# A change to a kernel

A Trainium2 kernel in raw Bass. Each change is traced through the code before it is run; then its result is given, and at the end why.

## The inputs

The reference program's inputs, by name, type and shape:

~~~text
x: float32 [32, 64, 128]
ctx_1024: float32 [32, 1601, 128]
L0_xattn_qkv_w: float32 [384, 128]
L0_xattn_qkv_b: float32 [384]
L0_xattn_sa_out_w: float32 [128, 128]
L0_xattn_sa_out_b: float32 [128]
L0_xattn_in_proj_w: float32 [384, 128]
L0_xattn_in_proj_b: float32 [384]
L0_xattn_mha_out_w: float32 [128, 128]
L0_xattn_mha_out_b: float32 [128]
L0_xattn_lin1_w: float32 [512, 128]
L0_xattn_lin1_b: float32 [512]
L0_xattn_lin2_w: float32 [128, 512]
L0_xattn_lin2_b: float32 [128]
L0_xattn_ln1_g: float32 [128]
L0_xattn_ln1_b: float32 [128]
L0_xattn_ln2_g: float32 [128]
L0_xattn_ln2_b: float32 [128]
L0_xattn_ln3_g: float32 [128]
L0_xattn_ln3_b: float32 [128]
L0_attn_wq: float32 [128, 128]
L0_attn_w_down: float32 [128, 64]
L0_attn_wk_up: float32 [64, 128]
L0_attn_wv_up: float32 [64, 128]
L0_attn_wo: float32 [128, 128]
L0_ffn_gate_weight: float32 [32, 128]
L0_ffn_e_score_correction_bias: float32 [32]
L0_ffn_experts_gate_up: float32 [32, 128, 128]
L0_ffn_experts_down: float32 [32, 128, 64]
L0_ffn_shared_gate_w: float32 [128, 128]
L0_ffn_shared_up_w: float32 [128, 128]
L0_ffn_shared_down_w: float32 [128, 128]
L1_xattn_W_Q: float32 [128, 128]
L1_xattn_b_Q: float32 [128]
L1_xattn_W_K: float32 [128, 128]
L1_xattn_b_K: float32 [128]
L1_xattn_W_V: float32 [128, 128]
L1_xattn_b_V: float32 [128]
L1_xattn_W_O: float32 [128, 128]
L1_xattn_b_O: float32 [128]
L1_attn_Wq: float32 [128, 128]
L1_attn_bq: float32 [128]
L1_attn_Wk: float32 [128, 128]
L1_attn_bk: float32 [128]
L1_attn_Wv: float32 [128, 128]
L1_attn_bv: float32 [128]
L1_attn_Wo: float32 [128, 128]
L1_attn_bo: float32 [128]
L1_attn_Ws1: float32 [128, 64]
L1_attn_bs1: float32 [64]
L1_attn_Ws2: float32 [64, 1]
L1_attn_bs2: float32 [1]
L1_ffn_W_in: float32 [2040, 128]
L1_ffn_b_in: float32 [2040]
L1_ffn_W_out: float32 [128, 2040]
~~~

## The kernel

This version passes the check below. Parts that the changes do not touch are left out, as marked.

~~~python
from contextlib import ExitStack
import numpy as np
import concourse.bass as bass
from concourse import mybir
ALU = mybir.AluOpType
ACT = mybir.ActivationFunctionType
AX = mybir.AxisListType
F32 = mybir.dt.float32
BF16 = mybir.dt.bfloat16
B, S, D, NK = 32, 64, 128, 1601
N = B * S
CH = 512
NC = N // CH
# ... lines 14 to 18 left out
TREES, NODES, INNER, LEAVES = 8, 255, 127, 128
FF = 512
SEL_K = 16
RAW = 96
ROWS = 98
HALF = 50
PAD = 9
TILE = 128
KTILES = [(t * TILE, min(TILE, NK - t * TILE)) for t in range(-(-NK // TILE))]
BIG = 3e38
SLOTS = 4
ORDERS = {
    16: ("M0 K0 H0 K1 S0 H1 M1 P-1 K2 K3 S1 H2 H3 V0 M2 V1 S2 M3 P0 M4 S3 P1 M5 S4 M6 P2 S5 M7 P3 M8 S6 "
         "P4 M9 S7 M10 P5 S8 M11 P6 M12 S9 P7 M13 S10 M14 P8 M15 S11 P9 P10 S12 V2 V3 R0 P11 "),
    8: ("K0 K1 P-1 H0 K2 H1 H2 K3 V0 H3 S0 M0 M1 V1 M2 M3 S1 S2 M4 M5 M6 P0 P1 M7 M8 S3 M9 S4 M10 P2 M11 M12 V2 M13 "
        "S5 M14 S6 M15 V3 P3 P4 P5 R0 ")}
class Attention:
    def __init__(self, name, heads, cross, masked=False, values_k=D):
        self.name, self.H, self.cross, self.masked, self.values_k = name, heads, cross, masked, values_k
        self.d = D // heads
        self.hg = heads // 4
        self.W = heads * S
        per = 32 // (self.d + 1)
        sizes = [2] * 8 if heads == 16 else [1] * 8
        assert max(sizes) <= per
# ... lines 44 to 62 left out
        self.halved = heads == 16
        self.early = cross and heads == 16
        self.parts = 2 if self.halved else 1
# ... lines 66 to 70 left out
        if cross:
            self.score_banks, self.sum_bank, self.work_banks = (3, 3, 4) if self.halved else (4, 4, 3)
            self.stacks = 8 if self.halved else 6
            self.order = [(t[0], int(t[1:])) for t in ORDERS[heads].split()]
            self.opening = [("S", 0)] + [job for job in self.order if job != ("S", 0)]
            self.number_jobs()
            self.late = sum(1 for kind, j in self.order if kind == "P" and j < 0)
    def columns(self, head):
        return (head // 2 % 2 * 8 + head // 4 * 2 + head % 2) * S if self.halved else head * S
    def products(self):
        return [(r, i, quad, h0 + i, v0 + i * (self.d + 1) + h0 // 2 * PAD, r * S)
                for r in range(2) for i in range(self.pair) for gr, quad, h0, nh, v0, oc in self.groups if gr == r]
    def number_jobs(self):
        self.job_at, self.filled, self.freed, self.owner = {}, {}, {}, []
        count = {"act": 0, "dve": 0}
        def emptied(job, by):
            count[by] += 1
            self.freed[job][by] = count[by]
        def number(*job):
            if job[0] < B:
                self.job_at[job] = range(len(self.owner), len(self.owner) + self.banks_of(job))
                self.owner += [job] * self.banks_of(job)
                self.filled[job] = len(self.job_at)
                self.freed[job] = {}
                for by in self.emptied_by(job):
                    if by == "act" or job[1] != "K":
                        emptied(job, by)
        if self.early:
            for kind, j in PROLOGUE:
                if kind in "KMR":
                    number(1 if kind == "K" else 0, kind, j)
                if kind == "H":
                    emptied((1, "K", j), "dve")
# ... lines 104 to 110 left out
            for kind, j in self.order:
                if kind in AHEAD:
                    number(b + AHEAD[kind], kind, j)
                if kind == "H" and b + 2 < B:
                    emptied((b + 2, "K", j), "dve")
        self.total = dict(count)
    def banks_of(self, job):
        return 2 if job[1] == "M" and self.halved else 1
    def emptied_by(self, job):
        return {"K": ["act", "dve"], "V": ["act"], "M": ["dve"], "R": ["act", "dve"] if self.halved else ["act"]}[job[1]]
    def banks(self, job):
        first = 8 - self.work_banks
        return sorted(first + at % self.work_banks for at in self.job_at[job])
    def emptied_before(self, job):
        need = {}
        for at in self.job_at[job]:
            if at >= self.work_banks:
                for by, n in self.freed[self.owner[at - self.work_banks]].items():
                    need[by] = max(need.get(by, 0), n)
        return need
AHEAD = {"M": 1, "R": 1, "V": 1, "K": 2}
PROLOGUE = [(t[0], int(t[1:])) for t in (
    "M0 a2 M1 a3 M2 b2 M3 b3 M4 c2 M5 c3 K0 M6 H0 d2 K1 M7 d3 H1 K2 M8 H2 K3 M9 H3 v0 M10 M11 M12 M13 w0 M14 M15 R0").split()]
XA0 = Attention("xa0", 8, True)
SA0 = Attention("sa0", 16, False, masked=True, values_k=64)
XA1 = Attention("xa1", 16, True)
SA1 = Attention("sa1", 16, False, masked=True)
W_PARTS = [("mean", 1), ("centre", D), ("ones", D), ("c_q", D), ("c_k", D), ("c_v", D), ("c_o", D), ("c_wq", D), ("bias", 64),
           ("m_sel", 8), ("quad", 4), ("ident", D), ("xa0_k", D),
           ("xa0_v", XA0.NV), ("xa0_vb", XA0.NV), ("xa0_o", 2 * D), ("xa0_den", 2 * D + 64),
           ("lin1", FF), ("lin2", FF), ("rope", 2 * S), ("sa0_q", 2 * D), ("down", 64), ("sa0_k", 2 * D),
# ... lines 142 to 152 left out
B_PARTS = [("ident16", D), ("tree", INNER + LEAVES + 1), ("hm2", 2), ("hm4", 4), ("krow", S), ("qrow", S)]
# ... lines 154 to 157 left out
B_COLS = _o
# ... lines 159 to 162 left out
def kernel_body(nc, xT, ctxT, wpack, bpack, experts, picks, trees, outT):
# ... lines 164 to 166 left out
    with ctx:
# ... lines 168 to 170 left out
        def sem(name):
            if name not in sems:
                sems[name] = ctx.enter_context(nc.semaphore(name))
            return sems[name]
        ps = ctx.enter_context(nc.psum_tensor("ps", [128, 8, 512], F32))
        W = sb("W", [128, W_COLS], F32)
        WB = sb("WB", [128, B_COLS], BF16)
        X = sb("X", [128, N], F32)
# ... lines 179 to 191 left out
        V = sb("V", [128, 2, len(KTILES), 144], F32)
# ... lines 193 to 198 left out
        MX = sb("MX", [128, 2, 32], F32)
# ... lines 200 to 205 left out
        DEC = sb("DEC", [128, 2, CH], BF16)
        NSB = sb("NSB", [B, 2, S], BF16)
        def w(name, a=0, b=None, rows=128):
            o, n = W_AT[name]
            return W[0:rows, o + a:o + (n if b is None else b)]
        def wb(name, rows=128):
            o, n = B_AT[name]
            return WB[0:rows, o:o + n]
        def bias(name, rows=128):
            o = W_AT["bias"][0] + BIAS_AT[name]
            return W[0:rows, o:o + 1]
        def ck(t, c):
            return t[:, c * CH:(c + 1) * CH]
        def hi_bank(c):
            return ps[:, 4 + c, :]
        def lo_bank(c):
            return ps[:, c, :]
        def spread(role, eng, call, c, ready, bank=hi_bank):
            spread_s = sem("spread")
            if role == "pe":
                eng.wait_ge(*ready)
                for i in range(4):
                    mm = nc.tensor.matmul(bank(c)[:, i * 128:(i + 1) * 128],
                                          COL[:, 4 * c + i:4 * c + i + 1].broadcast_to([128, 128]), w("ident"),
                                          start=True, stop=True)
                mm.then_inc(spread_s, 1)
            return spread_s, NC * call + 1
        def layernorm(role, eng, call, src, dst, ready, gain=None, shift=None, banks_ready=None, step=None, c=None, bank=None):
# ... lines 234 to 237 left out
            first = NC * rows + 1
            lo, hi = (bank, bank) if bank is not None else (lo_bank, hi_bank)
            def pe_centre(c):
                if ready is not None:
                    eng.wait_ge(ready[0], ready[1] + c)
                nc.tensor.matmul(lo(c), w("centre"), ck(src, c), start=True, stop=True).then_inc(mean_s, 1)
            def pe_variance(c):
                eng.wait_ge(sq_s, n + c + 1)
                if bank is not None:
# ... lines 247 to 269 left out
            def dve_scale(c):
                eng.wait_ge(xc_s, n + c + 1)
                eng.wait_ge(sem("spread"), first + c)
                if gain is None:
# ... lines 274 to 277 left out
            if step is not None:
# ... lines 279 to 281 left out
                if step in by_role.get(role, {}):
                    by_role[role][step](c)
                return out_s, n + 1
            if role == "pe":
                pe_centre(0)
                pe_centre(1)
                if banks_ready is not None:
# ... lines 289 to 298 left out
            if role == "act":
# ... lines 300 to 308 left out
                if gain is not None:
# ... lines 310 to 333 left out
        def split_halves(role, eng, call, done, stacked, kind, h, by_act=(), by_sp=None):
# ... lines 335 to 349 left out
        def stack_queries(eng, name, first, begin, end):
            cols = slice(first * CH, (first + 2) * CH)
            for i, (g, h, part) in enumerate((g, h, part) for g in range(4) for h in range(2) for part in range(2)):
                row, c0 = 64 * h, 32 * g + 16 * h
                if begin <= i < end:
                    if part == 0:
                        eng.dma_start(QS[row:row + 32, g, cols],
                                      HLQ[c0:c0 + 16, 0:1, cols].broadcast_to([16, 2, 2 * CH])).then_inc(sem(name), 16)
                    else:
                        eng.dma_start(QS[row + 34:row + 50, g, cols], HLQ[c0:c0 + 16, 1, cols]).then_inc(sem(name), 16)
        def project_split(role, eng, call, weights, bname, ready, parts, bank=lo_bank, chunks=range(NC), at=None, free=None):
            pe_s, hi_s, lo_s = sem("proj_sum"), sem("proj_hi"), sem("proj_lo")
            for c in chunks:
                n = at(c) if at else call * NC + c
                if role == "pe":
# ... lines 365 to 367 left out
                    nc.tensor.matmul(bank(c), weights, ck(T, c), start=True, stop=True).then_inc(pe_s, 1)
                if role == "act":
                    eng.wait_ge(pe_s, n + 1)
                    nc.scalar.activation(ck(parts[:, 0, :], c), bank(c), ACT.Identity,
                                         bias=bias(bname)).then_inc(hi_s, 1)
                if role == "dve":
                    eng.wait_ge(hi_s, n + 1)
                    nc.vector.scalar_tensor_tensor(ck(parts[:, 1, :], c), bank(c), bias(bname), ck(parts[:, 0, :], c),
# ... lines 376 to 392 left out
        def cross_attention(role, eng, att, part, bname, inputs_ready=None, banks_ready=None, step=None):
# ... lines 394 to 397 left out
            freed = {"act": sem("cross_freed_act"), "dve": sem("cross_freed_dve")}
            filled = sem(f"{t}_filled")
# ... lines 400 to 402 left out
            past = 1 if att is XA1 else 0
            items = B * past
# ... lines 405 to 420 left out
            def lowered(b):
                return sem("cross_low"), items + b + 1
# ... lines 423 to 426 left out
            def work(job):
                banks = att.banks(job)
                return ps[:, banks[0], :] if len(banks) == 1 else ps[:, banks[0]:banks[1] + 1:banks[1] - banks[0], :]
            def banks_free(job):
                for by, count in att.emptied_before(job).items():
                    eng.wait_ge(freed[by], XA0.total[by] * past + count)
            def emptied(job, by):
                return freed[by], XA0.total[by] * past + att.freed[job][by]
            def filled_with(job):
                return filled, att.filled[job]
            def unit(b, x):
                return b * NE + x
            def score_bank(b, x, i):
                return ps[:, (2 * unit(b, x) + i) % att.score_banks, :]
            def score_banks(b, x):
                first, last = sorted((2 * unit(b, x) + i) % att.score_banks for i in range(2))
                return ps[:, first:last + 1:last - first, :]
# ... lines 444 to 447 left out
            def pe_keys(b, j):
# ... lines 449 to 459 left out
                mm.then_inc(filled, 1)
            def pe_values(b, j):
# ... lines 462 to 471 left out
                mm.then_inc(filled, 1)
            early_filled, early_act, early_dve = (sem(f"early_{k}") for k in ("filled", "act", "dve"))
            def early_bank(j):
                return ps[:, 6 + j % 2, :]
            def pe_early_keys(j):
                c0, n = att.kchunks[j]
                if j == 0:
                    eng.wait_ge(sem("weights_lo"), 2 * past + 2)
                    eng.wait_ge(*lowered(0))
                    eng.wait_ge(sem("proj_lo"), NC + 2)
# ... lines 482 to 511 left out
            def pe_maxima(b, j):
                job = (b, "M", j)
                g, c0, n = att.mjobs[j]
                if j == 0:
                    eng.wait_ge(qbuilt, items + b + 1)
# ... lines 517 to 519 left out
                if att.halved:
# ... lines 521 to 527 left out
                mm.then_inc(filled, 1)
            def pe_shift_rows(b, j):
                job = (b, "R", j)
                if j == 0:
                    eng.wait_ge(negm, items + b + 1)
                banks_free(job)
                for g in range(4):
                    for h in range(2) if att.halved else (None,):
                        unit_at, row = (g, 96) if h is None else (2 * g + h, 32 + 64 * h)
                        mm = nc.tensor.matmul(work(job)[row:row + 2, g * 128:(g + 1) * 128], MH[:, b % 2, unit_at, :],
                                              wb("ident16"), start=True, stop=True, tile_position=(0, row))
                mm.then_inc(filled, 1)
            def pe_scores(b, x):
                if x == 0:
                    if att.early and b == 0:
                        eng.wait_ge(sem("proj_lo"), 2 * NC)
                    for by in att.freed[(b, "R", 0)]:
                        eng.wait_ge(*emptied((b, "R", 0), by))
                if unit(b, x):
                    if att.halved:
                        eng.wait_ge(*scored(b, x - 1, 1))
                    elif unit(b, x) > 1:
                        eng.wait_ge(*scored(b, x - 2, 1))
                for ti, tile in enumerate(att.exps[x]):
                    k0, n = att.tiles[tile]
                    for g in range(4):
                        if att.halved:
                            for h in range(2):
                                mm = nc.tensor.matmul(score_bank(b, x, h)[0:n, g * 128:(g + 1) * 128], KST[half[h], b % 3, g, k0:k0 + n],
                                                      QW[half[h], b % 3, g * 128:(g + 1) * 128], start=True, stop=True,
                                                      tile_position=(64 * h, 0))
                        else:
                            mm = nc.tensor.matmul(score_bank(b, x, ti)[0:n, g * 128:(g + 1) * 128], KST[0:ROWS, b % 3, g, k0:k0 + n],
                                                  QW[0:ROWS, b % 3, g * 128:(g + 1) * 128], start=True, stop=True)
                mm.then_inc(scores, 1)
            def pe_product(b, x):
                if x == 0:
# ... lines 565 to 568 left out
                    if b:
                        eng.wait_ge(oev, items + b)
# ... lines 571 to 573 left out
                for ti, tile in enumerate(att.exps[x]):
                    _, n = att.tiles[tile]
                    for r, quad, h0, nh, v0, oc in att.groups:
                        m = nh * (att.d + 1)
                        mm = nc.tensor.matmul(
# ... lines 579 to 581 left out
                            skip_group_check=True, tile_position=(0, 32 * quad))
                mm.then_inc(pv, 1)
            def pe_value_bias():
                for r, quad, h0, nh, v0, oc in att.groups:
                    m = nh * (att.d + 1)
                    mm = nc.tensor.matmul(ps[32 * quad:32 * quad + m, SUM, r:r + 1], w(f"{t}_vb", v0, v0 + m),
                                          w("mean", 0, 1), start=True, stop=True, skip_group_check=True,
# ... lines 589 to 596 left out
            def act_exp(b, x):
                n = att.tiles[att.exps[x][0]][1]
                banks = len(att.exps[x]) * att.W // 512
# ... lines 600 to 602 left out
                if att.halved:
                    for i in range(2):
                        nc.scalar.activation(Pb[0:n, buffer(b, x), i * 512:(i + 1) * 512], score_bank(b, x, i)[0:n, :],
                                             ACT.Exp, scale=att.scale).then_inc(exps, 1)
                else:
                    nc.scalar.activation(Pb[0:n, buffer(b, x), 0:banks * 512].rearrange("p (a c) -> p a c", a=banks),
                                         score_banks(b, x)[0:n, 0:banks, :], ACT.Exp, scale=att.scale).then_inc(exps, 1)
            def act_keys(b, j):
# ... lines 611 to 616 left out
                nc.scalar.activation(keys(b)[:, 0, c0:c0 + n], work(job)[:, 0:n], ACT.Identity, bias=bias(f"bk{t[-1]}")
                                     ).then_inc(freed["act"], 1)
            def act_values(b, j):
# ... lines 620 to 623 left out
                evict_values(b, j, work(job), freed["act"])
            def evict_values(b, j, bank, done):
                ts = att.vjobs[j]
                n = att.tiles[ts[0]][1]
                nc.scalar.activation(
                    V[0:n, b % 2, ts[0]:ts[0] + len(ts), 0:att.NV].rearrange("p t (h e) -> p t h e", h=att.H)[:, :, :, 0:att.d],
                    bank[0:n, 0:len(ts) * D].rearrange("p (t h e) -> p t h e", t=len(ts), h=att.H),
# ... lines 631 to 639 left out
            def pool_own(b):
# ... lines 641 to 645 left out
                eng.wait_ge(oev, items + b + 1)
# ... lines 647 to 650 left out
            def act_shift_rows(b):
                job = (b, "R", 0)
                eng.wait_ge(*filled_with(job))
                row = 32 if att.halved else 96
                nc.scalar.activation(QW[row:row + 2, b % 3, :], work(job)[row:row + 2, :], ACT.Copy).then_inc(freed["act"], 1)
            def dve_keys_low(b, j):
                job = (b, "K", j)
                c0, n = att.kchunks[j]
                eng.wait_ge(*emptied(job, "act"))
                nc.vector.scalar_tensor_tensor(keys(b)[:, 1, c0:c0 + n], work(job)[:, 0:n], bias(f"bk{t[-1]}"),
                                               keys(b)[:, 0, c0:c0 + n], ALU.add, ALU.subtract).then_inc(freed["dve"], 1)
            def dve_maxima(b, j):
                job = (b, "M", j)
                g, c0, n = att.mjobs[j]
                eng.wait_ge(*filled_with(job))
                if j == 0 and b >= 2:
                    eng.wait_ge(negm, items + b - 1)
                first, last = att.banks(job)[0], att.banks(job)[-1]
                if last - first > 1:
                    nc.vector.reduce_max(MX[:, b % 2, 2 * j:2 * j + 1], ps[:, first, 0:n], AX.X)
                    nc.vector.reduce_max(MX[:, b % 2, 2 * j + 1:2 * j + 2], ps[:, last, 0:n], AX.X).then_inc(freed["dve"], 1)
                elif att.halved:
                    nc.vector.reduce_max(MX[:, b % 2, 2 * j:2 * j + 2], work(job)[:, :, 0:n], AX.X).then_inc(freed["dve"], 1)
                else:
                    nc.vector.reduce_max(MX[:, b % 2, j:j + 1], work(job)[:, 0:n], AX.X).then_inc(freed["dve"], 1)
            def dve_shift(b):
                eng.wait_ge(*emptied((b, "M", len(att.mjobs) - 1), "dve"))
                top = MG[:, b % 2, 0:att.units]
                if att.halved:
                    nc.vector.reduce_max(top.rearrange("p (g h) -> p g h", h=2),
                                         MX[:, b % 2, :].rearrange("p (g c h) -> p g h c", g=4, h=2), AX.X).then_inc(mx, 1)
                else:
                    nc.vector.reduce_max(top, MX[:, b % 2, 0:16].rearrange("p (g c) -> p g c", g=4), AX.X).then_inc(mx, 1)
                eng.wait_ge(mx, 2 * items + 2 * b + 1)
# ... lines 685 to 687 left out
                eng.wait_ge(mx, 2 * items + 2 * b + 2)
                nc.vector.scalar_tensor_tensor(MH[:, b % 2, 0:att.units, 1], top, -1.0, MH[:, b % 2, 0:att.units, 0],
                                               ALU.mult, ALU.subtract).then_inc(negm, 1)
            def dve_shift_rows(b):
                job = (b, "R", 0)
                eng.wait_ge(*filled_with(job))
                nc.vector.tensor_copy(QW[96:98, b % 3, :], work(job)[96:98, :]).then_inc(freed["dve"], 1)
            def pool_queries(b):
                if b >= 3:
                    eng.wait_ge(scores, units + (b - 2) * NE)
                if b:
                    eng.wait_ge(qbuilt, items + b)
                rows = 64 + HALF if att.halved else RAW
                mask = HM[0:rows, :] if att.halved else wb("hm2", rows=rows)
# ... lines 702 to 709 left out
            def sp_context(b):
                if b == 2:
                    eng.wait_ge(sem("proj_sum"), NC * (past + 1))
                elif att.early and b == 3:
# ... lines 714 to 717 left out
            def sp_stack(b, begin=0, end=16):
# ... lines 719 to 725 left out
                if att.halved:
# ... lines 727 to 750 left out
            if part == "first":
# ... lines 752 to 761 left out
            def late_steps(kind, c):
                def bank(c):
                    return ps[:, c - 2, :]
                if kind in "abc":
                    layernorm(role, eng, 6, X, T, None, step={"a": "centre", "b": "variance", "c": "spread"}[kind], c=c, bank=bank)
                else:
                    project_split(role, eng, 1, w("xa1_q"), "bq1", (sem("ln_out"), 6 * NC + 1), HLQ, bank, (c,))
            if role == "pe":
                eng.wait_ge(sem("ones_set"), 2 + past)
                if att.early:
                    eng.wait_ge(early_act, 8)
                    eng.wait_ge(early_dve, 4)
                    for kind, j in PROLOGUE:
                        if kind == "M":
                            pe_maxima(0, j)
                        if kind == "K":
                            pe_keys(1, j)
                        if kind == "R":
                            pe_shift_rows(0, 0)
                        if kind == "v":
                            eng.wait_ge(ready, past + 1)
                            pe_value_bias()
                        if kind == "w":
                            pe_value_bias_out()
                        if kind in "abcd":
                            late_steps(kind, j)
                else:
                    eng.wait_ge(ready, past + 1)
                    pe_value_bias()
                    for j in range(4):
                        pe_values(0, j)
                    pe_value_bias_out()
                    for j in range(4):
                        pe_keys(1, j)
                    for j in range(len(att.mjobs)):
                        pe_maxima(0, j)
                    pe_shift_rows(0, 0)
                for b in range(B):
                    for kind, j in att.order if b else att.opening:
                        if kind == "S":
                            pe_scores(b, j)
                        if kind == "P" and j >= 0:
                            pe_product(b, j)
                        if kind == "P" and j < 0 and b:
                            pe_product(b - 1, NE + j)
                        if kind == "M" and b + 1 < B:
                            pe_maxima(b + 1, j)
# ... lines 809 to 816 left out
            if role == "act":
# ... lines 818 to 833 left out
                for b in range(B):
                    for kind, j in att.order if b else att.opening:
                        if kind == "S":
                            act_exp(b, j)
                        if kind == "P" and j == -1 and b:
# ... lines 839 to 846 left out
            if role == "dve":
# ... lines 848 to 879 left out
                for b in range(B):
                    for kind, j in att.order if b else att.opening:
# ... lines 882 to 885 left out
                        if kind == "R" and att.halved and b + 1 < B:
# ... lines 887 to 889 left out
            if role == "pool":
# ... lines 891 to 908 left out
                for b in range(B):
                    if b + 3 < B:
                        pool_context_low(b + 3)
                    for kind, j in att.order:
# ... lines 913 to 916 left out
                        if kind == "P" and j == -1 and b and att.pair == 2:
# ... lines 918 to 920 left out
            if role == "sp":
# ... lines 922 to 925 left out
                if att.early:
                    eng.wait_ge(sem("proj_lo"), 2 * NC)
# ... lines 928 to 936 left out
        def self_attention(role, eng, att, q_stacked, k_stacked, src, banks_ready, between=None):
            pairs, kk, rows = B // 2, att.values_k, HALF + 1
            past = 1 if att is SA1 else 0
            Oall = ABO[:, 0:B * att.NO].rearrange("p (b o) -> p b o", b=B)
            filled, mx, negm, qbuilt = (sem(f"self_{k}") for k in ("filled", "mx", "negm", "qbuilt"))
            scores, exps, pv, oev, ready = (sem(f"self_{k}") for k in ("scores", "exps", "pv", "oev", "ready"))
            freed = {"act": sem("self_freed_act"), "dve": sem("self_freed_dve")}
            before = pairs * past
            mask_rows = (sem("mask_rows"), 16 * (4 + 4 * past))
            half = [slice(64 * h, 64 * h + rows) for h in range(2)]
            owner, filled_at, emptied_at, count = [], {}, {}, {"act": 0, "dve": 0}
            emptied_by = {"V": {"dve": 1}, "M": {"dve": 1}, "R": {"act": 1, "dve": 1}}
            first = [("V", 0, 0), ("M", 0, 0), ("M", 0, 1), ("M", 1, 0), ("M", 1, 1), ("R", 0, 0), ("R", 0, 1),
# ... lines 950 to 952 left out
            for job in first + later:
                if job[1] < pairs:
                    owner.append(job)
                    filled_at[job] = len(owner)
                    by_job = {"act": 2} if job[0] == "R" and job[2] == 0 else emptied_by[job[0]]
                    for by, n in by_job.items():
                        count[by] += n
                    emptied_at[job] = {by: count[by] for by in by_job}
            def work(job):
                return ps[:, 4 + (filled_at[job] - 1) % 4, :]
            def emptied(job, by):
                return freed[by], past * count[by] + emptied_at[job][by]
            def bank_free(job):
                at = filled_at[job] - 1 - 4
                if at >= 0:
                    for by in emptied_at[owner[at]]:
                        eng.wait_ge(*emptied(owner[at], by))
            def filled_with(job):
                return filled, past * len(owner) + filled_at[job]
# ... lines 972 to 975 left out
            def pe_values(p):
                bank_free(("V", p, 0))
                nc.tensor.matmul(work(("V", p, 0))[:, 0:att.NV], src[0:kk, 2 * p * S:(2 * p + 2) * S],
                                 w(f"{att.name}_v", rows=kk), start=True, stop=True).then_inc(filled, 1)
            def pe_maxima(p):
                eng.wait_ge(qbuilt, 2 * before + 2 * p + 2)
# ... lines 982 to 992 left out
                mm.then_inc(filled, 2)
            def pe_shift_rows(p):
                eng.wait_ge(negm, before + p + 1)
                for u in range(2):
                    bank_free(("R", p, u))
                    for g in range(4):
                        for h in range(2):
                            row = 32 + 64 * h
                            mm = nc.tensor.matmul(work(("R", p, u))[row:row + 2, g * 128:(g + 1) * 128],
                                                  MH[:, p % 2, h * 8 + u * 4 + g, :], wb("ident16"),
                                                  start=True, stop=True, tile_position=(0, row))
                    mm.then_inc(filled, 1)
            def pe_scores(p):
                for u in range(2):
                    for by in emptied_at[("R", p, u)]:
                        eng.wait_ge(*emptied(("R", p, u), by))
                if before + p:
                    eng.wait_ge(exps, before + p)
                for g in range(4):
                    for u in range(2):
                        for h in range(2):
                            mm = nc.tensor.matmul(
                                ps[64 * u:64 * u + 64, h, g * 128:(g + 1) * 128], KSA[half[h], g, tokens(p, u)],
                                queries(p, u)[half[h], g * 128:(g + 1) * 128],
                                start=True, stop=True, skip_group_check=True, tile_position=(64 * h, 64 * u))
                mm.then_inc(scores, 1)
            def pe_product(p):
                eng.wait_ge(*emptied(("V", p, 0), "dve"))
                if p:
                    eng.wait_ge(oev, before + p)
                else:
                    eng.wait_ge(ready, past + 1)
                eng.wait_ge(exps, before + p + 1)
                for r, i, quad, head, v0, oc in att.products():
                    for u in range(2):
                        mm = nc.tensor.matmul(
# ... lines 1029 to 1031 left out
                            start=(r == 0 and i == 0), stop=(i == att.pair - 1), skip_group_check=True,
                            tile_position=(64 * u, 32 * quad))
                mm.then_inc(pv, 1)
            def act_exp(p):
                if p >= 2:
                    eng.wait_ge(pv, before + p - 1)
                eng.wait_ge(scores, before + p + 1)
                nc.scalar.activation(Pb[:, p % 2, :], ps[:, 0:2, :].rearrange("p a c -> p (a c)"), ACT.Exp, scale=att.scale
                                     ).then_inc(exps, 1)
            def act_shift_rows(p):
                for u in range(2):
                    eng.wait_ge(*filled_with(("R", p, u)))
                    for row in (32, 96) if u == 0 else (32,):
                        nc.scalar.activation(queries(p, u)[row:row + 2, :], work(("R", p, u))[row:row + 2, :], ACT.Copy
                                             ).then_inc(freed["act"], 1)
            def act_output(p):
                eng.wait_ge(pv, before + p + 1)
                nc.scalar.activation(Oall[:, 2 * p:2 * p + 2, :], ps[:, 2:4, 0:att.NO], ACT.Copy).then_inc(oev, 1)
            def dve_values(p):
                eng.wait_ge(*filled_with(("V", p, 0)))
                if p >= 2:
                    eng.wait_ge(pv, before + p - 1)
                by_head = [x.rearrange("p (g i e) -> p g i e", g=8, i=2)
                           for x in (work(("V", p, 0))[:, 0:att.NV], w(f"{att.name}_vb"))]
                nc.vector.tensor_tensor(VS[:, p % 2, :].rearrange("p (g i e) -> p g i e", g=8, i=3)[:, :, 0:3:2, :],
                                        by_head[0], by_head[1], ALU.add).then_inc(freed["dve"], 1)
            def dve_maxima(p):
                if p >= 2:
                    eng.wait_ge(negm, before + p - 1)
                for h in range(2):
                    eng.wait_ge(*filled_with(("M", p, h)))
                    nc.vector.reduce_max(MX[:, p % 2, 8 * h:8 * h + 8],
                                         work(("M", p, h)).rearrange("p (a c) -> p a c", a=att.units), AX.X
                                         ).then_inc(freed["dve"], 1)
            def dve_shift(p):
# ... lines 1067 to 1070 left out
                top = MX[:, p % 2, 0:16]
                nc.vector.scalar_tensor_tensor(MH[:, p % 2, :, 0], top, -2.0, top, ALU.mult, ALU.add).then_inc(mx, 1)
                eng.wait_ge(mx, before + p + 1)
                nc.vector.scalar_tensor_tensor(MH[:, p % 2, :, 1], top, -1.0, MH[:, p % 2, :, 0],
                                               ALU.mult, ALU.subtract).then_inc(negm, 1)
            def dve_shift_rows(p):
                eng.wait_ge(*filled_with(("R", p, 1)))
                nc.vector.tensor_copy(queries(p, 1)[96:98, :], work(("R", p, 1))[96:98, :]).then_inc(freed["dve"], 1)
            def pool_queries(p):
                if p >= 4:
                    eng.wait_ge(scores, before + p - 3)
                for u in range(2):
                    if before + p + u:
                        eng.wait_ge(qbuilt, 2 * before + 2 * p + u)
# ... lines 1085 to 1153 left out
        def attention_out(role, eng, att, call, wname, den, bname, dst, residual):
# ... lines 1155 to 1157 left out
            if att is XA1:
                outputs = sem("cross_own"), 3 * B
            else:
                outputs = (sem("cross_oev"), B) if att is XA0 else (sem("self_oev"), B // 2 * (1 + (att is SA1)))
            den_s, rec_s, spread_s, on_s, pe_s, out_s = (
                sem(f"ao_{k}") for k in ("den", "rec", "spread", "on", "pe", "out"))
            nb = CH // S
            n = call * NC
            DEN = hi_bank(3)
            REC = CT[:, 0, 0:CH]
            def normal(r, c):
                return Pb[:, c, r * CH:(r + 1) * CH]
# ... lines 1170 to 1173 left out
            def pe_denominators(c):
                for r in range(2):
                    for g in range(4):
                        items = Oall[:, nb * c + 2 * g:nb * c + 2 * g + 2, r * S:(r + 1) * S]
                        mm = nc.tensor.matmul(DEN[32 * g:32 * g + 32, part(c)], w(den, r * 32, r * 32 + 32), items,
                                              start=(r == 0), stop=(r == 1), skip_group_check=True, tile_position=(0, 32 * g))
# ... lines 1180 to 1206 left out
            def dve_out(c):
                eng.wait_ge(pe_s, n + c + 1)
                if bname is None:
# ... lines 1210 to 1237 left out
        def diagonal_attention(role, eng, ready):
# ... lines 1239 to 1286 left out
            for c in range(NC):
                spread_s, first = spread(role, eng, 1, c, (s["p"], c // 2 + 1))
            for c in range(NC):
                if role == "dve":
                    eng.wait_ge(s["vev"], c + 1)
                    eng.wait_ge(spread_s, first + c)
# ... lines 1293 to 1334 left out
        def add_to_stream(role, eng, ready):
            s = sem("l0_added")
            if role == "dve":
                for c in range(NC):
                    eng.wait_ge(ready[0], ready[1] + c)
                    nc.vector.tensor_tensor(ck(X, c), ck(X, c), ck(T, c), ALU.add).then_inc(s, 1)
            return s, 1
        def rotary(role, eng, kind, c, srcT, ready):
            s = {k: sem(f"rot_{k}") for k in ("pe", "cos", "sin", "rot", "hi", "hi_late", "lo")}
            at = c // 2 * 4 + c % 2 + (2 if kind == "k" else 0)
            lo, hi = lo_bank(at % 4), hi_bank(at % 4)
# ... lines 1346 to 1348 left out
            nb = CH // S
            if role == "pe":
                eng.wait_ge(*ready)
                if at >= 4:
                    eng.wait_ge(s["sin"], at - 3)
                nc.tensor.matmul(lo, w(wname, 0, D, rows=rows), srcT[0:rows, c * CH:(c + 1) * CH], start=True, stop=True)
                nc.tensor.matmul(hi, w(wname, D, 2 * D, rows=rows), srcT[0:rows, c * CH:(c + 1) * CH],
                                 start=True, stop=True).then_inc(s["pe"], 1)
            if role == "dve":
                def tab(k):
                    return W[:, o + k * S:o + (k + 1) * S].unsqueeze(1).broadcast_to([128, nb, S])
                eng.wait_ge(s["pe"], at + 1)
# ... lines 1361 to 1364 left out
                eng.wait_ge(s["cos"], at + 1)
                eng.wait_ge(s["sin"], at + 1)
                nc.vector.tensor_tensor(ck(sums, c), ck(sums, c), ck(Bt, c), ALU.add).then_inc(s["rot"], 1)
                if at >= 4:
                    eng.wait_ge(s["rot"], at + 1)
                    nc.vector.tensor_copy(ck(parts[:, 0, :], c), ck(sums, c)).then_inc(s["hi_late"], 1)
            if role == "act" and at < 4:
                eng.wait_ge(s["rot"], at + 1)
                nc.scalar.activation(ck(parts[:, 0, :], c), ck(sums, c), ACT.Copy).then_inc(s["hi"], 1)
            if role == "pool":
                if at < 4:
                    eng.wait_ge(s["hi"], at + 1)
                else:
                    eng.wait_ge(s["hi_late"], at - 3)
                nc.gpsimd.tensor_tensor(ck(parts[:, 1, :], c), ck(sums, c), ck(parts[:, 0, :], c),
                                        ALU.subtract).then_inc(s["lo"], 1)
        def latents(role, eng, c, ready):
            lat_pe, lat = sem("lat_pe"), sem("lat_out")
            bank = (lo_bank(3), lo_bank(2), lo_bank(3), hi_bank(3))[c]
            if role == "pe":
# ... lines 1385 to 1387 left out
                nc.tensor.matmul(bank[0:64, :], w("down"), ck(T, c), start=True, stop=True).then_inc(lat_pe, 1)
            if role == "act":
                eng.wait_ge(lat_pe, c + 1)
                nc.scalar.activation(C[0:64, c * CH:(c + 1) * CH], bank[0:64, :], ACT.Copy).then_inc(lat, 1)
        def moe_stage(role, eng, ready, beside):
# ... lines 1393 to 1395 left out
            def tables(h):
                at = 0
                for size in (E, E, 12, 8, 12, 8, 34, 8, 34, E):
                    yield V[:, h, :, :].rearrange("p t n -> p (t n)")[:, at:at + NT * size].rearrange("p (t e) -> p t e", t=NT)
                    at += NT * size
                yield V[:, h, :, :].rearrange("p t n -> p (t n)")[:, at:at + NT]
            BYE = C[0:E, :]
            RW = [Pb[:, 2, :], Pb[:, 3, :], ABO[:, 3 * N + SLOTS * 3 * D // 2:3 * N + SLOTS * 3 * D // 2 + 2 * CH]]
            XP = HLQ
            WL = ABO[:, 3 * N:4 * N].bitcast(BF16)[:, 0:SLOTS * 3 * D].rearrange("p (s n) -> p s n", s=SLOTS)
            HID = [Pb[:, 1, :], ABO[:, 0:2 * CH], ABO[:, 2 * CH:4 * CH]]
            HLO = [ABO[:, (4 + u) * CH:(5 + u) * CH].bitcast(BF16) for u in range(3)]
            def upper(x):
                return x.bitcast(BF16).rearrange("p (n t) -> p n t", t=2)[:, :, 1]
            def half(x, cc):
                return x[:, cc * CH:(cc + 1) * CH]
# ... lines 1412 to 1440 left out
            def dve_route(h, step):
                SC, SFC, GSC, GM8, GR, GM, MK, MK8, MR, TW, SM = tables(h)
                if step == 0:
# ... lines 1444 to 1447 left out
                    link(nc.vector.reduce_max(GSC[:, :, 0:NG], SFC.rearrange("p t (g s) -> p t g s", g=NG), AX.X))
# ... lines 1449 to 1466 left out
                if step == 6:
                    link(nc.vector.tensor_scalar(MR[:, :, 0:E], MR[:, :, 0:E], -BIG, None, ALU.is_equal))
                    link(nc.vector.tensor_tensor(TW, SC, MR[:, :, 0:E], ALU.mult))
                    link(nc.vector.reduce_sum(SM, TW, AX.X))
# ... lines 1471 to 1493 left out
            NI = E // 2 + 1
# ... lines 1495 to 1498 left out
            def ew(item_slot, k):
                if item_slot is None:
# ... lines 1501 to 1560 left out
            def act_item(sweep, item):
                for cc in range(2):
                    eng.wait_ge(s["gu"], unit(sweep, item, cc) + 1)
                    nc.scalar.activation(Pb[:, 0, cc * CH:(cc + 1) * CH], ps[:, 2 + cc, :], ACT.Silu
# ... lines 1565 to 1591 left out
            def sp_weights(sweep, item):
                at = routed_item(sweep, item)
                if at >= 3:
                    before = divmod(at - 3, NI - 1)
                    eng.wait_ge(s["hid"], unit(before[0], before[1] + 1, 1) + 1)
                for k in range(2):
                    e = 2 * (item - 1) + k
                    eng.dma_start(RW[at % 3][64 * k:64 * k + 64, :],
                                  ROUTED[e:e + 1, sweep * 1024:(sweep + 1) * 1024].broadcast_to([64, 1024])
                                  ).then_inc(spreads[at % 3], 16)
            if role == "sp":
                eng.wait_ge(ready[0], ready[1])
            items = [divmod(i, NI) for i in range(2 * NI)]
# ... lines 1605 to 1668 left out
        def tree_stage(role, eng, ready):
# ... lines 1670 to 1715 left out
            def down(n):
                g, slot, cc, c = split(n)
                first, last = g % TREES == 0, g % TREES == TREES - 1
# ... lines 1719 to 1723 left out
                three(ps[:, cc, :], tw(slot, 3), wl(slot, 3), Pb[:, n % 4, CH:2 * CH], HLO[:, n % 2, CH:2 * CH],
                      False, last).then_inc(s["down"], 1)
# ... lines 1726 to 1807 left out
        def choice_stage(role, eng, ready):
# ... lines 1809 to 1825 left out
            lo = sem("proj_lo")
# ... lines 1827 to 1892 left out
        def next_attention(role, eng, item):
            def bank(c):
# ... lines 1895 to 1901 left out
            if norm is not None:
                for c in range(2):
                    layernorm(role, eng, 6, X, T, (sem("moe_out"), 1), step=norm, c=c, bank=bank)
            if item == 6:
                project_split(role, eng, 1, w("xa1_q"), "bq1", (sem("ln_out"), 6 * NC + 1), HLQ, bank, (0, 1))
# ... lines 1907 to 1914 left out
            if item in range(7, 15) and role == "act":
                if item == 7:
                    eng.wait_ge(sem("proj_lo"), NC + 2)
# ... lines 1918 to 1920 left out
        def program(role, eng):
            first_w, stream, rest_w = sem("loaded_first"), sem("loaded_stream"), sem("loaded_rest")
            if role == "sp":
                eng.dma_start(W[:, 0:W_EARLY], wpack[:, 0:W_EARLY]).then_inc(first_w, 16)
                load_context(role, eng, XA0, 0)
                eng.dma_start(X[:, :], xT).then_inc(stream, 16)
                eng.dma_start(W[:, W_EARLY:], wpack[:, W_EARLY:]).then_inc(rest_w, 16)
                eng.dma_start(WB[:, :], bpack).then_inc(rest_w, 16)
# ... lines 1929 to 1956 left out
            if role == "sp":
                eng.wait_ge(sem("cross_scores"), B * XA0.NE)
                for stacked, line in ((KSA, "krow"), (QS, "qrow")):
                    for row in (HALF, 64 + HALF):
                        eng.dma_start(stacked[row:row + 1, :, :].rearrange("a g (b q) -> a (g b) q", b=B),
                                      wb(line, rows=1).unsqueeze(1).broadcast_to([1, 4 * B, S])).then_inc(sem("mask_rows"), 16)
# ... lines 1963 to 2024 left out
        def _(eng):
            program("pe", eng)
        @block.vector
        def _(eng):
            program("dve", eng)
        @block.scalar
        def _(eng):
            program("act", eng)
        @block.gpsimd
        def _(eng):
            program("pool", eng)
        @block.sync
        def _(eng):
# ... lines 2038 to 2071 left out
def _tree_paths():
    path = np.zeros((128, NODES + 1), np.float32)
    need = np.zeros(NODES, np.float32)
# ... lines 2075 to 2224 left out
~~~

## The check

Each version is built for the chip and then run in the instruction-level simulator with its race detector on. The run must end, and the outputs must be finite and agree with the reference within bounds. A version can fail by a data race, a semaphore race, a deadlock, NaN or inf, wrong values, a read of memory that it has not written, or a refusal by the build. The simulator fills memory that was never written with NaN and refuses most reads of bytes that still belong to an earlier tile.

## Change 1, to the kernel above

~~~diff
--- before.py
+++ after.py
@@ -28,8 +28,8 @@
 BIG = 3e38
 SLOTS = 4
 ORDERS = {
-    16: ("M0 K0 H0 K1 S0 H1 M1 P-1 K2 K3 S1 H2 H3 V0 M2 V1 S2 M3 P0 M4 S3 P1 M5 S4 M6 P2 S5 M7 P3 M8 S6 "
-         "P4 M9 S7 M10 P5 S8 M11 P6 M12 S9 P7 M13 S10 M14 P8 M15 S11 P9 P10 S12 V2 V3 R0 P11 "),
+    16: ("M0 K0 K1 H0 P-1 S0 H1 M1 K2 K3 P0 H2 H3 M2 S1 V0 V1 M3 S2 P1 M4 S3 M5 P2 S4 M6 P3 S5 M7 P4 S6 M8 "
+         "P5 M9 S7 P6 M10 S8 M11 P7 S9 M12 P8 S10 M13 P9 M14 S11 P10 M15 S12 V2 V3 P11 R0 "),
     8: ("K0 K1 P-1 H0 K2 H1 H2 K3 V0 H3 S0 M0 M1 V1 M2 M3 S1 S2 M4 M5 M6 P0 P1 M7 M8 S3 M9 S4 M10 P2 M11 M12 V2 M13 "
         "S5 M14 S6 M15 V3 P3 P4 P5 R0 ")}
 class Attention:
@@ -81,15 +81,34 @@
         return [(r, i, quad, h0 + i, v0 + i * (self.d + 1) + h0 // 2 * PAD, r * S)
                 for r in range(2) for i in range(self.pair) for gr, quad, h0, nh, v0, oc in self.groups if gr == r]
     def number_jobs(self):
-        self.job_at, self.filled, self.freed, self.owner = {}, {}, {}, []
+        self.job_at, self.before, self.filled, self.freed, self.owner = {}, {}, {}, {}, {}
         count = {"act": 0, "dve": 0}
+        self.pairs_taken, self.half_pair = 0, None
+        def next_banks(n):
+            first = 8 - self.work_banks
+            if not self.halved:
+                self.pairs_taken += 1
+                return [first + (self.pairs_taken - 1) % self.work_banks]
+            if n == 1 and self.half_pair is not None:
+                bank, self.half_pair = self.half_pair, None
+                return [bank]
+            at = first + 2 * (self.pairs_taken % (self.work_banks // 2))
+            self.pairs_taken += 1
+            if n == 1:
+                self.half_pair = at + 1
+                return [at]
+            if self.half_pair in (at, at + 1):
+                self.half_pair = None
+            return [at, at + 1]
         def emptied(job, by):
             count[by] += 1
             self.freed[job][by] = count[by]
         def number(*job):
             if job[0] < B:
-                self.job_at[job] = range(len(self.owner), len(self.owner) + self.banks_of(job))
-                self.owner += [job] * self.banks_of(job)
+                self.job_at[job] = next_banks(self.banks_of(job))
+                self.before[job] = [self.owner[bank] for bank in self.job_at[job] if bank in self.owner]
+                for bank in self.job_at[job]:
+                    self.owner[bank] = job
                 self.filled[job] = len(self.job_at)
                 self.freed[job] = {}
                 for by in self.emptied_by(job):
@@ -119,14 +138,12 @@
     def emptied_by(self, job):
         return {"K": ["act", "dve"], "V": ["act"], "M": ["dve"], "R": ["act", "dve"] if self.halved else ["act"]}[job[1]]
     def banks(self, job):
-        first = 8 - self.work_banks
-        return sorted(first + at % self.work_banks for at in self.job_at[job])
+        return self.job_at[job]
     def emptied_before(self, job):
         need = {}
-        for at in self.job_at[job]:
-            if at >= self.work_banks:
-                for by, n in self.freed[self.owner[at - self.work_banks]].items():
-                    need[by] = max(need.get(by, 0), n)
+        for last in self.before[job]:
+            for by, n in self.freed[last].items():
+                need[by] = max(need.get(by, 0), n)
         return need
 AHEAD = {"M": 1, "R": 1, "V": 1, "K": 2}
 PROLOGUE = [(t[0], int(t[1:])) for t in (
@@ -665,11 +682,7 @@
                 eng.wait_ge(*filled_with(job))
                 if j == 0 and b >= 2:
                     eng.wait_ge(negm, items + b - 1)
-                first, last = att.banks(job)[0], att.banks(job)[-1]
-                if last - first > 1:
-                    nc.vector.reduce_max(MX[:, b % 2, 2 * j:2 * j + 1], ps[:, first, 0:n], AX.X)
-                    nc.vector.reduce_max(MX[:, b % 2, 2 * j + 1:2 * j + 2], ps[:, last, 0:n], AX.X).then_inc(freed["dve"], 1)
-                elif att.halved:
+                if att.halved:
                     nc.vector.reduce_max(MX[:, b % 2, 2 * j:2 * j + 2], work(job)[:, :, 0:n], AX.X).then_inc(freed["dve"], 1)
                 else:
                     nc.vector.reduce_max(MX[:, b % 2, j:j + 1], work(job)[:, 0:n], AX.X).then_inc(freed["dve"], 1)
~~~

### Trace

1. Hunks in order.
 - ORDERS[16]: new token order for XA1. It moves the M, K, P, S, V and R work on the pe and act queues.
 - `number_jobs`: `job_at` becomes an explicit bank list from `next_banks`. `owner` becomes a dict keyed by bank, and `before[job]` holds the previous owners. It touches PSUM banks 4 to 7 for XA1 and 5 to 7 for XA0.
 - `banks` returns `job_at`. `emptied_before` takes its counts from `before`, and these feed waits on `cross_freed_act` and `cross_freed_dve`.
 - `dve_maxima`: the two-instruction form for banks that are not neighbours is removed. One `reduce_max` over `work(job)` remains, with one increment.

2. XA0, not halved, work_banks = 3. `next_banks` gives first + (pairs_taken - 1) % 3 after the increment, so 5, 6, 7, 5, and so on. The old code gave first + at % 3 with at = 0, 1, 2, which is the same. The owner of a bank is the job three places earlier, as before. ORDERS[8] is unchanged, so XA0 keeps its waits.

3. XA1, operand of the merged `reduce_max`. A two-bank job now always gets [4, 5] or [6, 7], so `banks[0]:banks[1] + 1:banks[1] - banks[0]` is 4:6:1 or 6:8:1. The access has two banks of n columns in PSUM and writes MX columns 2j and 2j+1. A single PSUM input on VectorE is legal. The removed branch held no wait and one increment, so the dve count per M job stays one.

4. Can a bank be handed out while its last owner is not recorded? `owner[bank] = job` is set for every bank at every allocation, and `before` is read just ahead of it. When a pair allocation covers a pending half, `if self.half_pair in (at, at + 1)` drops that half. No bank goes unrecorded, so the waits cover every reuse. The remaining question is whether those waits can be met.

5. Allocation through the prologue. `self.early` is true for XA1 (cross, 16 heads), so `for kind, j in PROLOGUE` numbers these jobs first, and PROLOGUE is not in the diff. With first = 4:
 - M0 to M5 take 4/5, 6/7, 4/5, 6/7, 4/5, 6/7, leaving pairs_taken = 6. Their dve counts are 1 to 6.
 - K0 (job (1,"K",0)) is single with no half pending. at = 4 + 2*(6 % 2) = 4, so it takes bank 4, with half_pair = 5 and pairs_taken = 7. Its act count is 1.
 - M6: at = 4 + 2*(7 % 2) = 6, banks 6/7, pairs_taken = 8, dve count 7.
 - H0: `emptied((1, "K", j), "dve")` gives K0 dve count 8.
 - K1: half_pair is 5, so it takes bank 5 and half_pair becomes None. Its act count is 2.
 - M7: at = 4 + 2*(8 % 2) = 4, banks 4/5. `before` = [K0, K1]. Its own dve count is 9.
 - H1: K1 gets dve count 10.

6. What does M7 wait for? `emptied_before` reads `self.freed[last]` after the whole numbering is done, so K1's dve entry is present. need["dve"] = max(8, 10) = 10. `banks_free` turns this into `eng.wait_ge(freed[by], XA0.total[by] * past + count)`, so the tensor queue must see XA0.total["dve"] + 10 before M7's matmuls.

7. Can the dve semaphore reach 10 without M7? The increments on `freed["dve"]` in this stretch come from `dve_maxima` and `dve_keys_low`. (`dve_shift_rows` needs R0, which comes later.) Ahead of M7 the tensor queue has issued M0 to M6, K0 and K1. These allow seven maxima increments and two low-key increments, nine in all. The tenth needs M7's own `reduce_max`, and that waits `filled_with(job)` for M7. K2 and M8 stand behind M7 on the same tensor queue, so they cannot supply it. Even if VectorE ran H1 before M7, the count would stop at 9.

8. Could an unseen line undo this? Lines 517 to 527 of `pe_maxima` are left out, so its `banks_free(job)` is not printed. `pe_shift_rows` prints that call, and `pe_maxima` defines `job`, which its printed lines do not otherwise use. A job filling reused banks needs this wait. If the call were absent, bank reuse would be unordered even in the passing version. The prologue loop of dve is also hidden, but step 7 does not depend on its order.

9. Did the old numbering avoid this with the same PROLOGUE? The old positions were M0 to M5 at 0 to 11, K0 at 12, M6 at 13 and 14, K1 at 15, and M7 at 16 and 17. M7 replaced 12 and 13, which are K0 (dve 8) and M6 (dve 7), so need = 8. M8 at 19 and 20 replaced 15 and 16: K1 (dve 10) and M7 (dve 9), both reached by then. The old rotation was consistent with the prologue, and pairing the singles pulled K1 under M7.

10. A second instance follows. K2: pairs_taken = 9, bank 6, half 7. M8 takes 4/5. K3 takes 7. M9: pairs_taken = 11, banks 6/7, with `before` = [K2, K3]. H3 stands behind M9 in "K3 M9 H3", so M9 would need a count that includes its own increment. It is the same fault, met later.

11. Steady order, briefly. In "K0 K1 H0 P-1 S0 H1 M1" both H0 and H1 precede M1, and in "K2 K3 P0 H2 H3 M2" H2 and H3 precede M2. The new order was fitted to pairs, and the prologue was not. P0 ahead of S1 waits on the exponentials of unit 0, whose scores were issued by S0, so that wait can be met. P11 ahead of R0 needs S11, which is already issued. Whether the hidden lines around 565 to 573 and 839 to 846 tie to other tokens is not visible.

12. Weighing. The bank records order every reuse, so they suggest no race. The wait at XA1's prologue M7 asks for dve count 10 when only 9 can be produced without M7, on every schedule. The tensor queue should stop there, VectorE should wait on M7's fill, and the other queues should starve behind them. The forecast is a deadlock in XA1's prologue.

Verdict before the run: it deadlocks (chance of passing: 3 in 100).

### Result

The version deadlocked.

~~~text
DeadlockException: Deadlock detected!
simulate(): machine quiescent with 43 timeline(s) still parked — deadlock:
  core 0 I-12067: parked on SemWait { wait: SyncWait { sync_type: semaphore, id: 113, ant_name: Some("cross_freed_dve"), wait_mode: sem_ge_imm, wait_value: Some(650), wait_reg: None }, receive_overhead_ns: 29 }
  core 0 I-28695: parked on SemWait { wait: SyncWait { sync_type: semaphore, id: 230, ant_name: Some("xa1_filled"), wait_mode: sem_ge_imm, wait_value: Some(10), wait_reg: None }, receive_overhead_ns: 7 }
[cut]
~~~

## Trying a fix

Step 7 already found this fault. The wait for `cross_freed_dve` 650 fits `M7`, with 10 above a base of likely 640, and the wait for `xa1_filled` 10 is its `dve_maxima`. Step 10 names the same slip at `M9`. `PROLOGUE` must put `H1` and `H3` before them.

~~~diff
--- before.py
+++ after.py
@@ -148,5 +148,5 @@
 AHEAD = {"M": 1, "R": 1, "V": 1, "K": 2}
 PROLOGUE = [(t[0], int(t[1:])) for t in (
-    "M0 a2 M1 a3 M2 b2 M3 b3 M4 c2 M5 c3 K0 M6 H0 d2 K1 M7 d3 H1 K2 M8 H2 K3 M9 H3 v0 M10 M11 M12 M13 w0 M14 M15 R0").split()]
+    "M0 a2 M1 a3 M2 b2 M3 b3 M4 c2 M5 c3 K0 M6 H0 d2 K1 H1 M7 d3 K2 M8 H2 K3 H3 M9 v0 M10 M11 M12 M13 w0 M14 M15 R0").split()]
 XA0 = Attention("xa0", 8, True)
 SA0 = Attention("sa0", 16, False, masked=True, values_k=64)
~~~

With `H1` ahead of `M7`, K1's dve count becomes 9 and `M7`'s own becomes 10; with `H3` ahead of `M9`, K3's becomes 13 and `M9`'s 14. Both waits then ask only for work whose inputs the tensor queue has already issued. The pair allocation traced through two items of the steady order shows no further wait of this kind. The risk lies in left-out waits tied to the new `ORDERS[16]`, which no run of XA1's main loop has yet tested. Chance of passing: 77 in 100.

The patched version passed the check.

The pass bears out the deadlock's cause and shows that the new `ORDERS[16]` runs with pairs; the patched version was not run on a chip. The patch cures the fault and keeps the whole change. It is the pairing of the change, not the patch, that makes `M7` and `M9` wait for the low halves of K1 and K3, whose banks they take. The patch numbers those low halves first, so that the counts can be reached. It also relies on the left-out prologue loop of `dve` issuing its work in the order of `PROLOGUE`. Neither move was run alone. The base of 640 rests on left-out numbering lines, as "likely" says. No other printed place needs mending.

## Why change 1 failed

The deciding rule comes from the code: a queue must not wait for a count that cannot be reached without work depending on an instruction behind that wait in the same queue. Before the change the rotation in `number_jobs` protected `PROLOGUE`, since each bank's last owner was emptied by work queued earlier. A chip would hang too; the Trainium skill's page on debugging hangs names unsatisfiable semaphore waits as a cause.

The trace in hindsight. The forecast was right, and steps 5 to 7 decided it. Step 8 rested on left-out lines of `pe_maxima`; the parked wait bears out that such a wait exists there. The trace left XA0's total symbolic, and a total of 32 × 20 = 640 makes the parked value fit, though part of that numbering is left out. Step 10's second instance also recounts: K3's dve count of 14 comes after `M9`'s own 13, so `M9` would block as well; it was not run alone. Step 11's view that the new `ORDERS[16]` is sound was not reached by the first run. The patched version keeps that order and passes, which bears it out.

To carry over. When a change alters how buffers or banks are assigned to a fixed job sequence, renumber the unchanged prologue as well as the loop, and check that each job's required release count can be reached by work that depends neither on that job nor on anything queued behind its wait.
